# A change to a kernel

A Trainium2 kernel in raw Bass. Each change is traced through the code before it is run; then its result is given, and at the end why.

## The inputs

From the reference program:

~~~python
kernel_name = 'mk_xattn_ffn_d4_seqx_r4_ba49c8'
~~~

The reference program's inputs, by name, type and shape:

~~~text
x: float32 [2, 1024, 256]
ctx_1024: float32 [2, 77, 256]
L0_xattn_Wq: float32 [256, 1024]
L0_xattn_Wkv: float32 [256, 2048]
L0_xattn_Wo: float32 [1024, 256]
L0_xattn_ln1_w: float32 [256]
L0_xattn_ln1_b: float32 [256]
L0_xattn_ln2_w: float32 [256]
L0_xattn_ln2_b: float32 [256]
L0_ffn_Wg: float32 [256, 8]
L0_ffn_bg: float32 [8]
L0_ffn_W1: float32 [8, 256, 256]
L0_ffn_b1: float32 [8, 256]
L0_ffn_W2: float32 [8, 256, 256]
L0_ffn_b2: float32 [8, 256]
L1_xattn_Wq: float32 [256, 256]
L1_xattn_bq: float32 [256]
L1_xattn_Wkv: float32 [512, 256]
L1_xattn_bkv: float32 [512]
L1_xattn_Wo: float32 [256, 256]
L1_xattn_bo: float32 [256]
L1_ffn_router_w: float32 [8, 256]
L1_ffn_router_b: float32 [8]
L1_ffn_temperature: float32 [1]
L1_ffn_wg: float32 [8, 256, 512]
L1_ffn_wp: float32 [8, 256, 512]
L1_ffn_wo: float32 [8, 512, 256]
L2_xattn_wq: float32 [256, 256]
L2_xattn_bq: float32 [256]
L2_xattn_wk: float32 [256, 256]
L2_xattn_bk: float32 [256]
L2_xattn_wv: float32 [256, 256]
L2_xattn_bv: float32 [256]
L2_xattn_wo: float32 [256, 256]
L2_xattn_bo: float32 [256]
L2_ffn_ln1_w: float32 [256]
L2_ffn_ln2_w: float32 [256]
L2_ffn_wq: float32 [256, 256]
L2_ffn_wk: float32 [256, 256]
L2_ffn_wv: float32 [256, 256]
L2_ffn_wo: float32 [256, 256]
L2_ffn_gate_w: float32 [8, 256]
L2_ffn_w1: float32 [8, 512, 256]
L2_ffn_w2: float32 [8, 256, 512]
L2_ffn_w3: float32 [8, 512, 256]
L3_ffn_phi: float32 [256, 64, 32]
L3_ffn_W: float32 [64, 256, 256]
L3_ffn_b: float32 [64, 256]
~~~

## The kernel

This version passes the check below. Parts that the changes do not touch are left out, as marked.

~~~python
from contextlib import ExitStack
import concourse.bass as bass
from concourse import mybir
ALU = mybir.AluOpType
ACT = mybir.ActivationFunctionType
F32 = mybir.dt.float32
F32R = mybir.dt.float32r
U32 = mybir.dt.uint32
AX = mybir.AxisListType
P = 128
B = 2
S = 1024
T = B * S
D = 256
C = D // P
CTX = 77
BLK = 512
NBLK = T // BLK
TILES = T // P
EPS = 1e-5
# ... lines 21 to 35 stand in the diff
        self.semaphores = []
        stack.callback(self.clear)
    def clear(self):
        for s in self.semaphores:
            self.nc.gpsimd.sem_clear(s)
    def sb(self, name, shape, dt=F32):
        return self.stack.enter_context(self.nc.sbuf_tensor(f"{self.stage}_{name}", shape, dt))
    def psum(self, name="banks"):
        return self.stack.enter_context(self.nc.psum_tensor(f"{self.stage}_{name}", [P, 8, BLK], F32))
    def sem(self, name):
        self.semaphores.append(self.stack.enter_context(self.nc.semaphore(f"{self.stage}_{name}")))
        return self.semaphores[-1]
def load_stage(nc, stage, pairs):
    with ExitStack() as stack:
        loaded = Scope(nc, stack, stage).sem("loaded")
        with nc.Block() as block:
            @block.sync
            def _(sp):
                for dst, src in pairs:
                    sp.dma_start(dst, src).then_inc(loaded, 16)
# ... lines 56 to 61 stand in the diff
        squared = sc.sb("squared", [P, GROUP, C, BLK])
        logvar = sc.sb("logvar", [P, GROUP, BLK])
        rstd = sc.sb("rstd", [P, GROUP, BLK])
# ... lines 65 to 67 left out
        ps = sc.psum()
        mean_ready, centred_ready, squared_ready = sc.sem("mean_ready"), sc.sem("centred_ready"), sc.sem("squared_ready")
        var_ready, log_ready, rstd_ready = sc.sem("var_ready"), sc.sem("log_ready"), sc.sem("rstd_ready")
        log2_ready, rstd2_ready, scaled = sc.sem("log2_ready"), sc.sem("rstd2_ready"), sc.sem("scaled")
        normed, shifted = sc.sem("normed"), sc.sem("shifted")
# ... lines 73 to 76 left out
        with nc.Block() as block:
# ... lines 78 to 83 left out
            def _(pe):
                def mean(n):
# ... lines 86 to 92 left out
                for n in range(-AHEAD, len(jobs)):
# ... lines 94 to 97 left out
                    w = jobs[n][3]
                    pe.wait_ge(squared_ready, n + 1)
# ... lines 100 to 105 stand in the diff
                    dve.wait_ge(*small)
                for n in range(len(jobs)) if not rms else []:
                    src, dst, t0, w = jobs[n][:4]
                    dve.wait_ge(mean_ready, n + 1)
                    dve.tensor_tensor(centred(n), src[:, :, t0:t0 + w], ps[:, n, 0:w].unsqueeze(1).broadcast_to([P, C, w]),
                                      ALU.subtract).then_inc(centred_ready, 1)
                for n, (_, dst, t0, w, scale, _, also) in enumerate(jobs):
                    if also is not None:
                        dst2, scale2 = also
                        dve.wait_ge(rstd2_ready, n + 1)
                        for c in range(C):
                            dve.scalar_tensor_tensor(out=dst2[:, c, t0:t0 + w], in0=centred(n)[:, c], scalar=scale2[:, c:c + 1],
                                                     in1=rstd2[:, n, 0:w], op0=ALU.mult, op1=ALU.mult).then_inc(scaled, 1)
# ... lines 119 to 162 left out
def norm_jobs(src, dst, scale=None, shift=None, twice=False, also=None):
    return [(src, dst, n * BLK, BLK, scale, None if shift is None else (shift, twice), also) for n in range(NBLK)]
# ... lines 165 to 171 stand in the diff
    PIECE = KEYS // 3
    PW = PIECE + 1
    KT = S // P + 1
# ... lines 175 to 179 left out
    OTHER = [slice(DH, P), slice(0, DH)]
# ... lines 181 to 184 left out
    with ExitStack() as stack:
        sc = Scope(nc, stack, "A")
# ... lines 187 to 193 left out
        part_max = sc.sb("part_max", [P, UNITS, 3])
        nmax = sc.sb("nmax", [P, UNITS])
# ... lines 196 to 202 stand in the diff
            for j in range(2):
                pool.memset(k_two[AUX[j]:AUX[j] + 1, :, j, :].bitcast(F32), 1.0).then_inc(ones_set, 1)
# ... lines 205 to 214 left out
        ps = sc.psum()
# ... lines 216 to 218 left out
        s = {n: sc.sem(n) for n in names.split()}
# ... lines 220 to 223 left out
        def units(engine, body, prologue=None):
# ... lines 225 to 234 left out
        def _(sp):
            def load_in(pair):
                sp.dma_start(wqkv[:, :, :, :], w_qkv[pair].rearrange("o p t c n -> p (o t) c n")).then_inc(s["in_loaded"], 16)
            def load_out(pair):
                sp.dma_start(wo[:, :], w_o[pair].rearrange("o p n -> p (o n)")).then_inc(s["out_loaded"], 16)
            def send_rows(m, b):
                sp.wait_ge(s["rows_ready"], m + 1)
# ... lines 242 to 244 left out
            def pair_of_units(hp, pair, following):
# ... lines 246 to 251 left out
                send_rows(2 * hp + 1, 1)
                if following is not None:
# ... lines 254 to 266 stand in the diff
                for blk in range(2):
                    for c in range(C):
# ... lines 269 to 276 left out
            def project_k(m, b):
                if isinstance(m, int) and m < 2:
                    pe.wait_ge(s["q_lo"], 2 * m + 2)
                else:
                    pe.wait_ge(s["x_added"], 2 * m - 2)
# ... lines 282 to 309 left out
            def rows(m):
# ... lines 311 to 492 left out
                dve.tensor_copy(nmax_rows[:, :], ps[0:UNITS, 7, 0:P]).then_inc(s["rows_ready"], 1)
            def add(n, b, c):
                dve.wait_ge(s["y_ps"], 2 * n + c + 1)
                part = x[:, c, b * S:(b + 1) * S]
                dve.tensor_tensor(part, part, bank_pair(6), ALU.add).then_inc(s["x_added"], 1)
# ... lines 498 to 534 left out
def chain(engine, sem):
    count = [0]
    def step(instruction):
        count[0] += 1
        instruction.then_inc(sem, 1)
        engine.wait_ge(sem, count[0])
    return step
def top_experts(dve, step, order, score, left, index, keep, firsts, onehots, tops):
    wide = [P, TILES, E]
    for k, hot in enumerate(onehots):
# ... lines 545 to 550 left out
        if k + 1 < len(onehots):
            step(dve.tensor_scalar(keep[:, :, :], hot, -1.0, 1.0, ALU.mult, ALU.add))
            step(dve.tensor_tensor(index[:, :, :], score[:, :, :], keep[:, :, :], ALU.mult))
            step(dve.tensor_scalar(keep[:, :, :], hot, -3.0e38, None, ALU.mult))
            step(dve.tensor_tensor(left[:, :, :], index[:, :, :], keep[:, :, :], ALU.add))
def moe(nc, name, kind, func, hidden, pairs, consts, x, y, t, plus, norm):
# ... lines 557 to 565 stand in the diff
    RAWS = len(t["soft_raw_loaded"])
    w_rows = t[f"{name}_w"]
    ROW = w_rows.shape[1]
    W_IN, W_OUT = pairs * C * hidden, MC * D
    PIECE = 1024
    PIECES, IN_PIECES = (W_IN + W_OUT) // PIECE, -(-W_IN // PIECE)
    biased = ROW > W_IN + W_OUT
# ... lines 573 to 593 stand in the diff
            bias_t = sc.sb("router_b", [P, E])
            small.append((bias_t[:, :], t[f"{name}_router_b"]))
            bias = bias_t[:, :]
        if kind == "sinkhorn":
            temp_t = sc.sb("temperature", [P, 1])
            small.append((temp_t[:, :], t[f"{name}_temperature"]))
# ... lines 600 to 628 stand in the diff
        h_hi = sc.sb("h_hi", [P, 2, MC, SLOT], F32R)
        h_lo = sc.sb("h_lo", [P, 2, MC, SLOT], F32R)
# ... lines 631 to 684 stand in the diff
                pool.indirect_dma_start(out=raw[:, i % RAWS, :], out_offset=None, in_=w_rows,
                                        in_offset=bass.IndirectOffsetOnAxis(ap=row_of[:, i:i + 1], axis=0))\
                    .then_inc(raw_loaded[i % RAWS], 16)
            pool.memset(ones_n[:, :], 1.0).then_inc(s["ones_ready"], 1)
            if rounds:
                pool.wait_ge(s["maxima_ready"], 1)
                pool.partition_all_reduce(colv[:, 1, :], colv[:, 0, :], P, bass.bass_isa.ReduceOp.max).then_inc(s["maxima_all"], 1)
# ... lines 692 to 718 stand in the diff
        @block.tensor
        def _(pe):
            pe.wait_ge(small_loaded, 16 * len(small))
# ... lines 722 to 726 left out
            for n in range(TILES // 2):
# ... lines 728 to 732 left out
                if n >= 4:
                    pe.wait_ge(s["tok_ready"], n - 3)
                for k in range(2):
                    for c in range(C):
                        at = 2 * n + k
                        mm = pe.transpose(ps[:, 4 + n % 4, k * D + c * P:k * D + (c + 1) * P], y[:, c, at * P:(at + 1) * P],
                                          consts["ident"][:, :])
                mm.then_inc(s["tok_ps"], 1)
            for r in range(rounds):
                pe.wait_ge(s["sums_ready"], r + 1)
                pe.matmul(ps[:, 1, 0:G], consts["ones"][:, :], colv[:, 3, :], start=True, stop=True).then_inc(s["sums_all"], 1)
# ... lines 744 to 752 stand in the diff
                    for h in range(H):
                        mm = pe.transpose(ps[:, T_BANKS[i % 2], (c * H + h) * P:(c * H + h + 1) * P],
                                          tile_in[:, i % LOADS, h, c * P:(c + 1) * P], consts["ident"][:, :])
                mm.then_inc(s["turned_ps"], 1)
# ... lines 757 to 773 left out
            def out(i):
                pe.wait_ge(s["w_lo_ready"], PIECES * i + PIECES)
                pe.wait_ge(s["h_lo_ready"], QS * (i + 1))
                if i >= 2:
                    pe.wait_ge(s["z_ready"], i - 1)
                for h in range(H):
                    k = 0
                    for m in range(MC):
                        for part, w_part in ((h_hi, 0), (h_lo, 0), (h_hi, 1)):
                            mm = pe.matmul(ps[:, OUT_BANKS[i % 2], h * D:(h + 1) * D], part[:, i % 2, m, h * P:(h + 1) * P],
# ... lines 784 to 790 stand in the diff
                for q in range(QS):
# ... lines 792 to 794 left out
                if i + 2 < SLOTS:
# ... lines 796 to 810 stand in the diff
            step = chain(dve, s["dve_step"])
# ... lines 812 to 824 left out
            dve.wait_ge(small_loaded, 16 * len(small))
# ... lines 826 to 860 left out
            dve.sem_inc(s["hot_ready"], 1)
# ... lines 862 to 888 left out
            dve.tensor_scalar(row_of[:, :], row_f[:, :], part_c[:, 0:1], None, ALU.add).then_inc(s["rows_ready"], 1)
# ... lines 890 to 892 left out
            step(dve.scalar_tensor_tensor(out=base, in0=base, scalar=float(SLOT), in1=shift, op0=ALU.mult, op1=ALU.subtract))
            step(dve.tensor_tensor(place[:, :], cum[:, :], total, ALU.subtract))
            step(dve.tensor_tensor(place[:, :], place[:, :], before, ALU.add))
# ... lines 896 to 936 stand in the diff
            def w_lo(i, j):
                dve.wait_ge(s["w_hi_ready"], PIECES * i + j + 1)
                cells = slice(j * PIECE, (j + 1) * PIECE)
                dve.tensor_tensor(w_split[:, i % 2, 1, cells], raw[:, i % RAWS, cells], w_split[:, i % 2, 0, cells].bitcast(F32),
                                  ALU.subtract).then_inc(s["w_lo_ready"], 1)
            def multiply(i, q):
                n = QS * i + q
                dve.wait_ge(s["active_ready"], n + 1)
                bank = ps[:, 1 + pairs * (n % 2) + 1, :].rearrange("p (m n) -> p m n", m=QM)
                dve.tensor_tensor(active[:, n % 2], active[:, n % 2], bank, ALU.mult).then_inc(s["product_ready"], 1)
            def h_low(i, q):
                n = QS * i + q
                dve.wait_ge(s["h_hi_ready"], n + 1)
                cells = slice(QM * q, QM * q + QM)
                dve.tensor_tensor(h_lo[:, i % 2, cells], active[:, n % 2], h_hi[:, i % 2, cells].bitcast(F32),
                                  ALU.subtract).then_inc(s["h_lo_ready"], 1)
            def leave(i):
                dve.wait_ge(s["out_ps"], i + 1)
                if i >= ZS:
                    dve.wait_ge(z_stored[i % ZS], stored_before[i % ZS] + 16 * H * (i // ZS))
                bank = ps[:, (5, 6)[i % 2], :].rearrange("p (h d) -> p h d", h=H)
                if biased:
# ... lines 959 to 968 stand in the diff
                more = list(range(PIECES)) if i + 1 < SLOTS else []
# ... lines 970 to 978 left out
                for j in more[IN_PIECES:]:
# ... lines 980 to 995 stand in the diff
                act.wait_ge(s["act_asked"], n)
                act.activation(out, in_, f).then_inc(s["act_done"], 1)
            act.wait_ge(s["by_expert_ps"], 1)
            act.activation(logits_t[:, :], ps[:, 0, :], ACT.Copy).then_inc(s["by_expert_ready"], 1)
            for n in range(TILES // 2):
                act.wait_ge(s["tok_ps"], n + 1)
                act.activation(y_tok[:, 2 * n:2 * n + 2, 0:D], ps[:, 4 + n % 4, :].rearrange("p (k d) -> p k d", k=2),
                               ACT.Copy).then_inc(s["tok_ready"], 1)
# ... lines 1004 to 1007 left out
            def hi(i):
                act.wait_ge(s["turned_ps"], i + 1)
# ... lines 1010 to 1013 left out
            def w_hi(i, j):
# ... lines 1015 to 1018 left out
                cells = slice(j * PIECE, (j + 1) * PIECE)
                act.activation(w_split[:, i % 2, 0, cells], raw[:, i % RAWS, cells], ACT.Copy).then_inc(s["w_hi_ready"], 1)
            def activate(i, q):
# ... lines 1022 to 1025 left out
                bank = ps[:, 1 + pairs * (n % 2), :].rearrange("p (m n) -> p m n", m=QM)
                if biased:
                    for m in range(QM):
                        at = W_IN + W_OUT + QM * q + m
# ... lines 1030 to 1055 left out
def context_attention(nc, name, consts, x, y, ctx, t):
    DH = 16
# ... lines 1058 to 1066 left out
    with ExitStack() as stack:
        sc = Scope(nc, stack, name)
# ... lines 1069 to 1091 left out
        ps = sc.psum()
# ... lines 1093 to 1097 left out
        Q, ROWS = "q", "rows"
# ... lines 1099 to 1103 left out
        def rows_of(r):
            return slice(RG * r, RG * r + RG)
        def half_of(h):
# ... lines 1107 to 1280 left out
            def add(blk, c):
                dve.wait_ge(s["y_ps"], C * blk + c + 1)
                part = x[:, c, blk * BLK:(blk + 1) * BLK]
                dve.scalar_tensor_tensor(out=part, in0=ps[:, y_bank(blk, c), :], scalar=out_bias[:, c:c + 1], in1=part,
                                         op0=ALU.add, op1=ALU.add).then_inc(s["x_added"], 1)
# ... lines 1286 to 1316 left out
def self_attention(nc, consts, h, r, t):
    GROUPS, NH, DH = 4, 4, 16
    HR = P // 2
    KT = S // P
# ... lines 1321 to 1326 left out
    den, y_out, both, spread, value, piece, now, rows = "den", "y", "both", "spread", "value", "piece", "now", "rows"
# ... lines 1328 to 1367 left out
        sc = Scope(nc, stack, "F1")
# ... lines 1369 to 1383 left out
        raw = sc.sb("raw", [P, S])
# ... lines 1385 to 1388 left out
        ps = sc.psum()
# ... lines 1390 to 1393 left out
        def rows_of(hd):
            return slice(HR * (hd % 2), HR * (hd % 2) + HR)
# ... lines 1396 to 1653 left out
def align_stage(nc, consts, x, y, ctx, t):
    CK = 16
    W = S // CK
    SLOTS = CTX + CK - 1
    PAD = CK - 1
    ROWS = CTX + 2 * PAD
    LANES = 32 * B
# ... lines 1661 to 1670 left out
    with ExitStack() as whole:
# ... lines 1672 to 1679 left out
            norm = sc.sb("norm", [CTX, B])
# ... lines 1681 to 1756 left out
        with ExitStack() as stack:
            sc = Scope(nc, stack, "G2")
            move = sc.sb("move", [LANES, 2, SLOTS + 1, W + 1])
            left = sc.sb("left", [LANES, SLOTS + 1, W + 1])
# ... lines 1761 to 1800 left out
            def _(dve):
# ... lines 1802 to 1830 left out
                for i, n in enumerate(reversed(range(SLOTS))):
# ... lines 1832 to 1835 left out
                    cells = bass.AP(row.tensor, row.offset, [list(row.ap[0]), [1, 2], [1, W]])
# ... lines 1837 to 1847 left out
                    dve.tensor_tensor(part, part, ps[:, C * n:C * n + C, :], ALU.add).then_inc(s["x_added"], 1)
# ... lines 1849 to 1861 left out
def slots_stage(nc, consts, x, y, t, phi, phi_loaded, out):
    N, PS = 64, 32
    SL = N * PS
    Q = SL // BLK
    TB = S // P
    G = SL // P
    GE = P // PS
    assert G == TILES
    slots_dram = nc.dram_tensor("slots", [B, P, C, SL], F32).ap()
    with ExitStack() as outer:
        oc = Scope(nc, outer, "H")
        y_tok = oc.sb("y_tok", [P, TILES, D])
# ... lines 1874 to 1886 left out
        with ExitStack() as stack:
# ... lines 1888 to 1911 left out
            def _(pe):
# ... lines 1913 to 1919 left out
                                              y[:, c, tile * P:(tile + 1) * P], consts["ident"][:, :])
                    mm.then_inc(s["turned_ps"], 1)
                def gather(n):
                    q, m = steps[n]
                    pe.wait_ge(s["dispatch_ready"], B * n + B)
                    if n == 0:
                        pe.wait_ge(s["turned"], TURNS)
                    if m == 0 and q:
                        pe.wait_ge(s["staged_ready"], B * q)
                    for b in range(B):
                        for c in range(C):
                            mm = pe.matmul(ps[:, 4 + C * b + c, :], y_tok[:, b * TB + m, c * P:(c + 1) * P],
                                           dispatch[:, n % 2, b, :], start=m == 0, stop=m == TB - 1)
                    mm.then_inc(s["slots_ps"], 1)
# ... lines 1934 to 1961 left out
            def _(dve):
                def stage_out(q, b):
                    dve.wait_ge(s["slots_ps"], TB * (q + 1))
                    to = staged[:, b]
                    if q == Q - 1:
                        to = slots[b][:, :, q * BLK:(q + 1) * BLK]
# ... lines 1968 to 2001 left out
        with ExitStack() as stack:
# ... lines 2003 to 2016 left out
            def _(sp):
                def load(i):
                    if i >= RING:
                        sp.wait_ge(s["experts_ps"], i - RING + 1)
                        sp.wait_ge(s["made_ready"], B * (i - RING + 1))
                    if i:
                        sp.dma_start(w[i % RING][:, :, :, :], t["H_w"][order[i]]).then_inc(w_loaded[i % RING], 16)
                    sp.dma_start(bias[:, i % RING, :], t["H_b"][order[i]]).then_inc(bias_loaded[i % RING], 16)
                load(0)
                for q in range(Q - 1):
                    load(q + 1)
                    for b in range(B):
                        cells = (slice(None), slice(None), slice(q * BLK, (q + 1) * BLK))
# ... lines 2030 to 2092 left out
        with ExitStack() as stack:
            sc = Scope(nc, stack, "H3")
            RING = 4
            BT = BLK // P
            HALVES = S // BLK
# ... lines 2098 to 2111 left out
            def _(sp):
                for blk in range(NBLK):
                    sp.wait_ge(s["x_added"], blk + 1)
                    cells = (slice(None), slice(None), slice(blk * BLK, (blk + 1) * BLK))
# ... lines 2116 to 2130 left out
                def add(b):
                    dve.wait_ge(s["used"], HALVES * G * (b + 1))
                    for half in range(HALVES):
                        blk = b * HALVES + half
                        part = x[:, :, blk * BLK:(blk + 1) * BLK]
                        dve.tensor_tensor(part, part, ps[:, C * blk:C * blk + C, :], ALU.add).then_inc(s["x_added"], 1)
# ... lines 2137 to 2149 left out
            def _(pe):
                for n, (b, g, half) in enumerate(parts):
# ... lines 2152 to 2154 left out
                    for c in range(C):
                        bank = ps[:, C * (b * HALVES + half) + c, :]
                        hi, lo = (made[:, m % (RING // 2), low, c, :] for low in range(2))
                        pe.matmul(bank, hi, share[:, n % RING, 0, :], start=g == 0, stop=False)
                        pe.matmul(bank, hi, share[:, n % RING, 1, :], start=False, stop=False)
                        mm = pe.matmul(bank, lo, share[:, n % RING, 0, :], start=False, stop=g == G - 1)
                    mm.then_inc(s["used"], 1)
# ... lines 2162 to 2168 stand in the diff
        x = sc.sb("x", [P, C, T])
# ... lines 2170 to 2178 stand in the diff
        with ExitStack() as layer:
# ... lines 2180 to 2187 stand in the diff
            small = [(consts["mean"][:, :], t["c_mean"]), (consts["eps"][:, :], t["c_eps"])] \
                + [(v[:, :], t["L0_xattn_" + k]) for k, v in lnw.items()]
            loads = [(*small[0], small_loaded)] + [(x[x_block(n)], t["x"][x_block(n)], x_loaded[n]) for n in range(NBLK)] \
                + [(dst, src, small_loaded) for dst, src in small[1:]] + [(ctx[:, :, :], t["ctx"], ctx_loaded)] \
                + [(consts[n][:, :], t["c_" + n], ctx_loaded) for n in ("ident", "ones")]
            arrivals = [[(small_loaded, 16 * len(small)), (x_loaded[n], 16)] for n in range(NBLK)] + [[(ctx_loaded, 48)]]
            jobs = norm_jobs(x, y, scale=lnw["ln2_w"], shift=lnw["ln2_b"], twice=True) \
                + [(ctx, ctx_n, 0, B * CTX, lnw["ln1_w"], (lnw["ln1_b"], False), None)]
# ... lines 2196 to 2202 stand in the diff
        moe(nc, "D", "sinkhorn", ACT.Relu, 2 * D, 2, consts, x, y, t, [y],
            lambda early: norm_stage(nc, "nD", consts, norm_jobs(x, y), early=early))
        context_attention(nc, "E", consts, x, y, ctx, t)
        with ExitStack() as layer:
            ls = Scope(nc, layer, "F0")
            r = ls.sb("r", [P, C, T])
            lnw = {k: ls.sb(k, [P, C]) for k in ("ln1_w", "ln2_w")}
            lnw_loaded = ls.sem("lnw_loaded")
# ... lines 2211 to 2217 left out
        with ExitStack() as layer:
            ls = Scope(nc, layer, "H0")
# ... lines 2220 to 2223 left out
def lay_out(np, i):
    def feat(a):
        return a.T.reshape(-1, P, a.shape[0]).transpose(1, 0, 2)
    def rows(w):
# ... lines 2228 to 2232 left out
    def everywhere(v):
        return np.broadcast_to(v, (P,) + v.shape)
# ... lines 2235 to 2239 left out
    t = {"x": feat(i["x"].reshape(T, D)), "ctx": feat(i["ctx_1024"].reshape(B * CTX, D)),
         "c_mean": np.full((P, P), 1.0 / D, np.float32), "c_ident": np.eye(P, dtype=np.float32),
         "c_ones": np.ones((P, P), np.float32), "c_eps": everywhere(np.array([EPS, EPS * EPS], np.float32)),
         "c_before": np.triu(np.ones((P, P), np.float32), 1), "c_part": np.arange(P, dtype=np.float32).reshape(P, 1),
         "c_slots": everywhere(np.arange(0, T, SLOT, dtype=np.float32)),
# ... lines 2245 to 2250 stand in the diff
    wq, wkv = i["L0_xattn_Wq"], i["L0_xattn_Wkv"]
    stacked = np.stack([wq, wkv[:, :1024], wkv[:, 1024:]])
# ... lines 2253 to 2285 left out
    place = np.zeros((P, 4, 2, P), np.float32)
# ... lines 2287 to 2325 left out
~~~

## The check

Each version is built for the chip and then run in the instruction-level simulator with its race detector on. The run must end, and the outputs must be finite and agree with the reference within bounds. A version can fail by a data race, a semaphore race, a deadlock, NaN or inf, wrong values, a read of memory that it has not written, or a refusal by the build. The simulator fills memory that was never written with NaN and refuses most reads of bytes that still belong to an earlier tile.

## Change 1, to the kernel above

~~~diff
--- before.py
+++ after.py
@@ -21,15 +21,9 @@
 E = 8
 SLOT = 256
 MOE_CHOICES = {"B": 1, "D": 2, "F": 2}
-ROUTE = {1: 1, 2: 5}
 def slots_of(choices):
     return (choices * T + E * (SLOT - 1)) // SLOT
 SLOTS_MAX = slots_of(2)
-def zero_rows(engine, cells, zeros, zeroed):
-    flat = cells.rearrange("(p r) d -> p (r d)", p=P)
-    run = max(n for n in range(1, BLK + 1) if flat.shape[1] % n == 0)
-    cells = flat.rearrange("p (k n) -> p k n", n=run)
-    engine.dma_start(cells, zeros[:, 0:run].unsqueeze(1).broadcast_to(list(cells.shape))).then_inc(zeroed, 16)
 class Scope:
     def __init__(self, nc, stack, stage):
         self.nc, self.stack, self.stage = nc, stack, stage
@@ -56,6 +50,7 @@
                 sp.wait_ge(loaded, 16 * len(pairs))
 def norm_stage(nc, stage, consts, jobs, rms=False, early=(), arrivals=None, small=None, meanwhile=None):
     GROUP = 5
+    FILLING = 8
     assert len(jobs) <= GROUP
     with ExitStack() as stack:
         sc = Scope(nc, stack, stage)
@@ -100,6 +95,8 @@
                     for c in range(C):
                         mm = pe.matmul(ps[:, n, 0:w], consts["mean"][:, :], squared[:, n, c, 0:w], start=c == 0, stop=c == C - 1)
                     mm.then_inc(var_ready, 1)
+                for _ in range(FILLING):
+                    pe.matmul(ps[:, GROUP, :], consts["mean"][:, :], squared[:, 0, 0, :], start=True, stop=True)
             @block.vector
             def _(dve):
                 if small:
@@ -165,7 +162,7 @@
 def wait(engine, semaphore, value):
     if not isinstance(value, int) or value > 0:
         engine.wait_ge(semaphore, value)
-def latent_attention(nc, consts, x, a, ctx_n, w_qkv, w_o, t, zeros, slots_zeroed, norm):
+def latent_attention(nc, consts, x, a, ctx_n, w_qkv, w_o, norm):
     HP = 8
     DH = 64
     KEYS = S + CTX
@@ -196,7 +193,6 @@
         nmax_rows = sc.sb("nmax_rows", [UNITS, P], F32R)
         zeroed, ones_set, in_loaded, out_loaded = (sc.sem(n) for n in "zeroed ones_set in_loaded out_loaded".split())
         def clear(pool):
-            pool.memset(zeros[:, :], 0.0)
             for buf in (k_two, q_two, k_one):
                 pool.memset(buf[:, :, :, :].bitcast(F32), 0.0).then_inc(zeroed, 1)
             pool.wait_ge(zeroed, 3)
@@ -254,13 +250,9 @@
                     send_rows(2 * hp + 2, 0)
             send_rows(0, 0)
             pair_of_units(0, None, slice(1, 2))
-            zero_rows(sp, t["scratch_D_in"], zeros, slots_zeroed)
             with sp.Fori(1, HP - 1) as hp:
                 pair_of_units(hp, bass.ds(hp, 1), bass.ds(hp + 1, 1))
             pair_of_units(HP - 1, slice(HP - 1, HP), None)
-            zero_rows(sp, t["scratch_B_in"], zeros, slots_zeroed)
-            zero_rows(sp, t["scratch_F_in"], zeros, slots_zeroed)
-            sp.wait_ge(slots_zeroed, 16 * len(MOE_CHOICES))
         @block.tensor
         def _(pe):
             def project(operand, b):
@@ -557,9 +549,7 @@
     K = 1 if kind == "top1" else 2
     KT = K * TILES
     N = E * KT
-    SLOTS, XC = slots_of(K), ROUTE[K]
-    DW = D + XC
-    FIRST_EXPERT, SWAP, OTHER = D, slice(D + 1, D + 3), slice(D + 3, D + 5)
+    SLOTS = slots_of(K)
     MOST = T // SLOT
     G = B * E
     MC = hidden // P
@@ -573,21 +563,25 @@
     QM = 2
     QS = MC // QM
     H = SLOT // P
-    GATHERS, ZS, LOADS = 2, 3, 3
+    HALVES = SLOTS * H
+    ZS, LOADS = 3, len(t["soft_tile_loaded"])
+    MARK_RUNS = 4
+    RUN = KT // MARK_RUNS
+    ROUND = 12582912.0
     BT = BLK // P
     ER = P // NBLK
     rounds = 3 if kind == "sinkhorn" else 0
     wide = [P, TILES, E]
-    slots_dram, made_dram = t[f"scratch_{name}_in"], t[f"scratch_{name}_out"]
+    y_dram, made_dram = t[f"scratch_{name}_in"], t[f"scratch_{name}_out"]
     with ExitStack() as stack:
         sc = Scope(nc, stack, name)
         router_w = sc.sb("router_w", [P, C, ER])
         order = sc.sb("order", [P, E])
         tri = sc.sb("tri", [P, P])
         steps_c, tiles_c, part_c = sc.sb("steps_c", [P, MOST]), sc.sb("tiles_c", [P, SLOTS]), sc.sb("part_c", [P, 1])
-        token_c, slot_c = sc.sb("token_c", [P, TILES]), sc.sb("slot_c", [P, SLOTS, H])
+        token_c, slot_c, count_c = sc.sb("token_c", [P, TILES]), sc.sb("slot_c", [P, HALVES]), sc.sb("count_c", [P, P])
         small = [(router_w[:, :, :], t[f"{name}_router_w"]), (order[:, :], t["c_order"]), (tri[:, :], t["c_before"]),
-                 (token_c[:, :], t["c_token"]), (slot_c[:, :, :], t["c_slot"][:, 0:SLOTS * H].rearrange("p (i h) -> p i h", h=H)),
+                 (token_c[:, :], t["c_token"]), (slot_c[:, :], t["c_slot"][:, 0:HALVES]), (count_c[:, :], t["c_count"]),
                  (steps_c[:, :], t["c_slots"][:, 0:MOST]), (tiles_c[:, :], t["c_tiles"][:, 0:SLOTS]), (part_c[:, :], t["c_part"])]
         bias = temperature = None
         if f"{name}_router_b" in t:
@@ -600,29 +594,32 @@
             temperature = temp_t[:, 0:1]
         small_loaded = sc.sem("small_loaded")
         norm([(dst, src, small_loaded) for dst, src in small])
-        logits_t = sc.sb("logits_t", [P, BLK])
-        score, left, index, keep, expd = (sc.sb(n, wide) for n in ("score", "left", "index", "keep", "expd"))
-        hot = sc.sb("hot", [P, E, K, TILES])
-        rowv = sc.sb("rowv", [P, 10, TILES])
-        colv = sc.sb("colv", [P, 5, G])
-        temp = sc.sb("temp", [P, 2])
-        ones_n = sc.sb("ones_n", [P, N])
-        cum, place = sc.sb("cum", [P, N]), sc.sb("place", [P, N])
-        per_e = sc.sb("per_e", [P, 5, E])
-        fits = sc.sb("fits", [P, E, MOST])
-        over = sc.sb("over", [P, SLOTS, E])
-        expert_f, row_f = sc.sb("expert_f", [P, SLOTS]), sc.sb("row_f", [P, SLOTS])
         row_of = sc.sb("row_of", [P, SLOTS], U32)
-        slot_f = sc.sb("slot_f", [P, KT])
-        slot_of = sc.sb("slot_of", [P, KT], U32)
-        group_expert = sc.sb("group_expert", [P, SLOTS])
-        choice = sc.sb("choice", [P, SLOTS, H, 1])
-        route = sc.sb("route", [P, SLOTS, H, 2])
-        dest_of = sc.sb("dest_of", [P, SLOTS, H], U32)
-        y_tok = sc.sb("y_tok", [P, TILES, DW])
+        dest_of, token_of = sc.sb("dest_of", [P, HALVES], U32), sc.sb("token_of", [P, HALVES], U32)
+        gate_of = sc.sb("gate_of", [P, SLOTS, H, 1])
+        y_tok = sc.sb("y_tok", [P, TILES, D])
         raw = sc.sb("raw", [P, RAWS, ROW])
         w_split = sc.sb("w_split", [P, 2, 2, PIECES * PIECE], F32R)
-        tile_in = sc.sb("tile_in", [P, LOADS, H, DW])
+        with ExitStack() as routing:
+            rs = Scope(nc, routing, name)
+            logits_t = rs.sb("logits_t", [P, BLK])
+            score, left, index, keep, expd = (rs.sb(n, wide) for n in ("score", "left", "index", "keep", "expd"))
+            hot = rs.sb("hot", [P, E, K, TILES])
+            rowv = rs.sb("rowv", [P, 10, TILES])
+            colv = rs.sb("colv", [P, 5, G])
+            temp = rs.sb("temp", [P, 2])
+            ones_n = rs.sb("ones_n", [P, N])
+            cum, place = rs.sb("cum", [P, N]), rs.sb("place", [P, N])
+            per_e = rs.sb("per_e", [P, 5, E])
+            fits = rs.sb("fits", [P, E, MOST])
+            over = rs.sb("over", [P, SLOTS, E])
+            expert_f, row_f = rs.sb("expert_f", [P, SLOTS]), rs.sb("row_f", [P, SLOTS])
+            slot_f = rs.sb("slot_f", [P, KT])
+            half_of = rs.sb("half_of", [P, 3, KT])
+            row_in, own = rs.sb("row_in", [P, KT]), rs.sb("own", [P, KT])
+            in_row, in_half = rs.sb("in_row", [P, KT, P]), rs.sb("in_half", [P, KT, K, HALVES])
+            dest_f, back_f, token_f = (rs.sb(n, [P, HALVES]) for n in ("dest_f", "back_f", "token_f"))
+        tile_in = sc.sb("tile_in", [P, LOADS, H, D])
         y_hi = sc.sb("y_hi", [P, 2, C, SLOT], F32R)
         y_lo = sc.sb("y_lo", [P, 2, C, SLOT], F32R)
         active = sc.sb("active", [P, 2, QM, SLOT])
@@ -631,54 +628,49 @@
         z = sc.sb("z", [P, ZS, H, D])
         ps = sc.psum()
         names = """by_expert_ps by_expert_ready logits_ps dve_step act_asked act_done maxima_ready maxima_all sums_ready sums_all
-                   ones_ready tok_ps tok_ready hot_ready prefix_ps rows_ready slots_ready plus_added
+                   ones_ready tok_ps tok_ready hot_ready prefix_ps rows_ready y_stored marked table_ps tokens_ready plus_added
                    turned_ps hi_ready lo_ready w_hi_ready w_lo_ready hidden_ps active_ready product_ready
-                   h_hi_ready h_lo_ready out_ps z_ready chosen swapped routed dest_ready back_ps x_added"""
+                   h_hi_ready h_lo_ready out_ps z_ready dest_ready summed back_ps x_added"""
         s = {n: sc.sem(n) for n in names.split()}
         raw_loaded, raw_before = t["soft_raw_loaded"], [16 * n for n in t["soft_fetches"]]
-        scattered, scattered_before = t["soft_scattered"], 16 * t["soft_scatters"][0]
+        tile_loaded, loaded_before = t["soft_tile_loaded"], [16 * n for n in t["soft_gathers"]]
         z_stored, stored_before = t["soft_z_stored"], [16 * n for n in t["soft_stores"]]
         for n in range(RAWS):
             t["soft_fetches"][n] += len(range(n, SLOTS, RAWS))
-        t["soft_scatters"][0] += KT
+        for n in range(LOADS):
+            t["soft_gathers"][n] += H * len(range(n, SLOTS, LOADS))
         for n in range(ZS):
             t["soft_stores"][n] += H * len(range(n, SLOTS, ZS))
-        tile_loaded = [sc.sem(f"tile_loaded{n}") for n in range(LOADS)]
         back_loaded = [sc.sem(f"back_loaded{n}") for n in range(NBLK)]
         product_ready = s["product_ready"] if pairs == 2 else s["active_ready"]
         hot_flat = hot[:, :, :, :].rearrange("p e k t -> p (e k t)")
         hots = [hot[:, :, k, :].rearrange("p e t -> p t e") for k in range(K)]
-        taken = y_tok[:, :, 0:D]
+        spent = raw[:, :, :].rearrange("p r w -> p (r w)")[:, 0:(K - 1) * TILES * D].rearrange("p (n d) -> p n d", d=D)
         block = stack.enter_context(nc.Block())
         def weight_in(i, which, pair, c, m):
             at = (pair * C + c) * hidden + m * P
             return w_split[:, i % 2, which, at:at + P]
         def weight_out(i, which, m):
             return w_split[:, i % 2, which, W_IN + m * D:W_IN + (m + 1) * D]
-        def rows_of(dram, i):
-            return dram[i * SLOT:(i + 1) * SLOT, :].rearrange("(h p) d -> p h d", p=P)
+        def taken(g, k):
+            at = (g * K + k) * BT
+            return (y_tok[:, at:at + BT, :] if at < TILES else spent[:, at - TILES:at - TILES + BT, :])
         def stored_count(n):
             return stored_before[n] + 16 * H * len(range(n, SLOTS, ZS))
         def from_tokens(g, k):
             return made_dram[k * T + g * BLK:k * T + (g + 1) * BLK, :].rearrange("(n p) d -> p n d", p=P)
         @block.sync
         def _(sp):
-            def load(i):
-                if i >= LOADS:
-                    sp.wait_ge(s["turned_ps"], i - LOADS + 1)
-                    sp.wait_ge(s["dest_ready"], i - LOADS + 1)
-                sp.dma_start(tile_in[:, i % LOADS], rows_of(slots_dram, i)).then_inc(tile_loaded[i % LOADS], 16)
-            sp.wait_ge(scattered, scattered_before + 16 * KT)
-            for i in range(SLOTS):
-                load(i)
+            for g in range(NBLK):
+                sp.wait_ge(s["tok_ready"], BT // 2 * (g + 1))
+                sp.dma_start(y_dram[g * BLK:(g + 1) * BLK, :].rearrange("(n p) d -> p n d", p=P),
+                             y_tok[:, g * BT:(g + 1) * BT, :]).then_inc(s["y_stored"], 16)
+            sp.wait_ge(s["y_stored"], 16 * NBLK)
             for n in range(ZS):
                 sp.wait_ge(z_stored[n], stored_count(n))
             for g in range(NBLK):
-                if g >= GATHERS:
-                    sp.wait_ge(s["back_ps"], g - GATHERS + 1)
                 for k in range(K):
-                    at = ((g % GATHERS) * K + k) * BT
-                    sp.dma_start(taken[:, at:at + BT, :], from_tokens(g, k)).then_inc(back_loaded[g], 16)
+                    sp.dma_start(taken(g, k), from_tokens(g, k)).then_inc(back_loaded[g], 16)
         @block.gpsimd
         def _(pool):
             def fetch(i):
@@ -692,27 +684,33 @@
             pool.wait_ge(s["rows_ready"], 1)
             for i in range(RAWS - 1):
                 fetch(i)
-            pool.wait_ge(s["slots_ready"], 1)
-            pool.wait_ge(s["tok_ready"], TILES // 2)
-            for k in range(K):
-                for n in range(TILES):
-                    if k * TILES + n == KT // 2:
-                        fetch(RAWS - 1)
-                    pool.indirect_dma_start(out=slots_dram, in_=y_tok[:, n, :], in_offset=None,
-                                            out_offset=bass.IndirectOffsetOnAxis(ap=slot_of[:, k * TILES + n:k * TILES + n + 1], axis=0))\
-                        .then_inc(scattered, 16)
+            def gather(i):
+                if i >= LOADS:
+                    pool.wait_ge(s["turned_ps"], i - LOADS + 1)
+                for h in range(H):
+                    at = i * H + h
+                    pool.indirect_dma_start(out=tile_in[:, i % LOADS, h, :], out_offset=None, in_=y_dram,
+                                            in_offset=bass.IndirectOffsetOnAxis(ap=token_of[:, at:at + 1], axis=0))\
+                        .then_inc(tile_loaded[i % LOADS], 16)
+            pool.wait_ge(s["y_stored"], 16 * NBLK)
+            pool.wait_ge(s["tokens_ready"], 1)
+            for i in range(LOADS):
+                gather(i)
+            fetch(RAWS - 1)
+            pool.wait_ge(s["dest_ready"], 1)
             def store(i):
                 pool.wait_ge(s["z_ready"], i + 1)
-                pool.wait_ge(s["dest_ready"], i + 1)
                 for h in range(H):
+                    at = i * H + h
                     pool.indirect_dma_start(out=made_dram, in_=z[:, i % ZS, h, :], in_offset=None,
-                                            out_offset=bass.IndirectOffsetOnAxis(ap=dest_of[:, i, h:h + 1], axis=0))\
+                                            out_offset=bass.IndirectOffsetOnAxis(ap=dest_of[:, at:at + 1], axis=0))\
                         .then_inc(z_stored[i % ZS], 16)
             for i in range(RAWS, SLOTS):
                 pool.wait_ge(s["w_lo_ready"], PIECES * (i - RAWS + 1))
                 if biased:
                     pool.wait_ge(s["z_ready"], i - RAWS + 1)
                 fetch(i)
+                gather(i)
                 store(i - RAWS)
             for i in range(SLOTS - RAWS, SLOTS):
                 store(i)
@@ -744,9 +742,14 @@
             pe.wait_ge(s["hot_ready"], 1)
             pe.matmul(ps[:, 2, 0:N], tri[:, :], hot_flat, start=True, stop=True)
             pe.matmul(ps[:, 3, 0:N], consts["ones"][:, :], hot_flat, start=True, stop=True).then_inc(s["prefix_ps"], 1)
+            for r in range(KT):
+                pe.wait_ge(s["marked"], r // RUN + 1)
+                mm = pe.matmul(ps[:, 2, 0:K * HALVES], in_row[:, r, :], in_half[:, r, :, :].rearrange("p k n -> p (k n)"),
+                               start=r == 0, stop=r == KT - 1)
+            mm.then_inc(s["table_ps"], 1)
             T_BANKS, OUT_BANKS = (0, 7), (5, 6)
             def turn(i):
-                pe.wait_ge(tile_loaded[i % LOADS], 16 * (i // LOADS + 1))
+                pe.wait_ge(tile_loaded[i % LOADS], loaded_before[i % LOADS] + 16 * H * (i // LOADS + 1))
                 if i >= 2:
                     pe.wait_ge(s["lo_ready"], i - 1)
                 for c in range(C):
@@ -784,7 +787,6 @@
                                            weight_out(i, w_part, m), start=k == 0, stop=k == 3 * MC - 1)
                             k += 1
                 mm.then_inc(s["out_ps"], 1)
-            pe.wait_ge(s["slots_ready"], 1)
             for i in range(2):
                 turn(i)
             for i in range(SLOTS):
@@ -796,15 +798,16 @@
                     turn(i + 2)
             out(SLOTS - 1)
             for g in range(NBLK):
-                pe.wait_ge(back_loaded[g], 16 * K)
+                if K == 1:
+                    pe.wait_ge(back_loaded[g], 16)
+                else:
+                    pe.wait_ge(s["summed"], g + 1)
                 if g >= 2:
                     pe.wait_ge(s["x_added"], g - 1)
                 for n in range(BT):
                     for c in range(C):
-                        for k in range(K):
-                            at = ((g % GATHERS) * K + k) * BT + n
-                            mm = pe.matmul(ps[:, 1 + C * (g % 2) + c, n * P:(n + 1) * P], taken[:, at, c * P:(c + 1) * P],
-                                           consts["ident"][:, :], start=k == 0, stop=k == K - 1)
+                        mm = pe.transpose(ps[:, 1 + C * (g % 2) + c, n * P:(n + 1) * P], taken(g, 0)[:, n, c * P:(c + 1) * P],
+                                          consts["ident"][:, :])
                 mm.then_inc(s["back_ps"], 1)
         @block.vector
         def _(dve):
@@ -896,41 +899,43 @@
             step(dve.tensor_tensor(by_e(place[:, :]), by_e(place[:, :]), base.unsqueeze(2).broadcast_to([P, E, KT]), ALU.add))
             step(dve.tensor_tensor(place[:, :], place[:, :], hot_flat, ALU.mult))
             step(dve.tensor_reduce(slot_f[:, :], place[:, :].rearrange("p (e r) -> p r e", e=E), AX.X, ALU.add))
-            dve.wait_ge(s["tok_ready"], TILES // 2)
+            step(dve.tensor_scalar(half_of[:, 0, :], slot_f[:, :], 1.0 / P, 0.5 / P - 0.5, ALU.mult, ALU.add))
+            step(dve.tensor_scalar(half_of[:, 1, :], half_of[:, 0, :], ROUND, None, ALU.add))
+            step(dve.tensor_scalar(half_of[:, 2, :], half_of[:, 1, :], -ROUND, None, ALU.add))
+            step(dve.scalar_tensor_tensor(out=row_in[:, :], in0=half_of[:, 2, :], scalar=float(-P), in1=slot_f[:, :],
+                                          op0=ALU.mult, op1=ALU.add))
             for k in range(K):
-                to = y_tok[:, :, D] if K == 1 else rowv[:, 5 + k, :]
-                step(dve.scalar_tensor_tensor(out=to, in0=token_c[:, :], scalar=float((k - K) * T),
-                                              in1=slot_f[:, k * TILES:(k + 1) * TILES], op0=ALU.add, op1=ALU.subtract))
-            if K == 2:
-                step(dve.tensor_copy(y_tok[:, :, FIRST_EXPERT], rowv[:, 7, :]))
-                for k, (to_first, to_other) in enumerate(((rowv[:, 5, :], rowv[:, 6, :]), (rowv[:, 3, :], rowv[:, 4, :]))):
-                    step(dve.tensor_tensor(y_tok[:, :, D + 1 + k], to_first, to_other, ALU.subtract))
-                    step(dve.tensor_copy(y_tok[:, :, D + 3 + k], to_other))
-            dve.tensor_copy(slot_of[:, :], slot_f[:, :]).then_inc(s["slots_ready"], 1)
-            step(dve.tensor_scalar(group_expert[:, :], expert_f[:, :], -1.0, float(E), ALU.mult, ALU.add))
-            for n in range(NBLK):
+                cells = slice(k * TILES, (k + 1) * TILES)
+                step(dve.scalar_tensor_tensor(out=own[:, cells], in0=token_c[:, :], scalar=float((k - K) * T),
+                                              in1=slot_f[:, cells], op0=ALU.add, op1=ALU.subtract))
+            gates = rowv[:, 3:5, :].rearrange("p k n -> p (k n)")
+            for n in range(MARK_RUNS):
+                cells = slice(n * RUN, (n + 1) * RUN)
+                at_half = [P, RUN, HALVES]
+                step(dve.tensor_tensor(in_half[:, cells, 0, :], count_c[:, 0:HALVES].unsqueeze(1).broadcast_to(at_half),
+                                       half_of[:, 2, cells].unsqueeze(2).broadcast_to(at_half), ALU.is_equal))
+                if K == 2:
+                    step(dve.tensor_tensor(in_half[:, cells, 1, :], in_half[:, cells, 0, :],
+                                           gates[:, cells].unsqueeze(2).broadcast_to(at_half), ALU.mult))
+                step(dve.tensor_tensor(in_half[:, cells, 0, :], in_half[:, cells, 0, :],
+                                       own[:, cells].unsqueeze(2).broadcast_to(at_half), ALU.mult))
+                dve.tensor_tensor(in_row[:, cells, :], count_c[:, :].unsqueeze(1).broadcast_to([P, RUN, P]),
+                                  row_in[:, cells].unsqueeze(2).broadcast_to([P, RUN, P]), ALU.is_equal).then_inc(s["marked"], 1)
+            def find_rows():
+                dve.wait_ge(s["table_ps"], 1)
+                step(dve.scalar_tensor_tensor(out=dest_f[:, :], in0=ps[:, 2, 0:HALVES], scalar=float(K * T), in1=slot_c[:, :],
+                                              op0=ALU.add, op1=ALU.add))
+                step(dve.tensor_scalar(back_f[:, :], dest_f[:, :], float(T), float(-T), ALU.is_ge, ALU.mult))
+                step(dve.tensor_tensor(token_f[:, :], dest_f[:, :], back_f[:, :], ALU.add))
+                dve.tensor_scalar(token_of[:, :], token_f[:, :], float(T - 1), None, ALU.min).then_inc(s["tokens_ready"], 1)
+                if K == 2:
+                    step(dve.tensor_copy(gate_of[:, :, :, 0].rearrange("p i h -> p (i h)"), ps[:, 2, HALVES:2 * HALVES]))
+                dve.tensor_copy(dest_of[:, :], dest_f[:, :]).then_inc(s["dest_ready"], 1)
+            def add_more(n):
                 cells = (slice(None), slice(None), slice(n * BLK, (n + 1) * BLK))
                 for more in plus:
                     dve.tensor_tensor(x[cells], x[cells], more[cells], ALU.add).then_inc(s["plus_added"], 1)
-            def find_rows(i):
-                dve.wait_ge(tile_loaded[i % LOADS], 16 * (i // LOADS + 1))
-                rows = tile_in[:, i % LOADS]
-                if K == 1:
-                    own = rows[:, :, D]
-                else:
-                    dve.tensor_scalar(choice[:, i], rows[:, :, FIRST_EXPERT:FIRST_EXPERT + 1], group_expert[:, i:i + 1], None,
-                                      ALU.is_equal).then_inc(s["chosen"], 1)
-                    dve.wait_ge(s["chosen"], i + 1)
-                    dve.tensor_tensor(route[:, i], rows[:, :, SWAP], choice[:, i].broadcast_to([P, H, 2]),
-                                      ALU.mult).then_inc(s["swapped"], 1)
-                    dve.wait_ge(s["swapped"], i + 1)
-                    dve.tensor_tensor(route[:, i], route[:, i], rows[:, :, OTHER], ALU.add).then_inc(s["routed"], 1)
-                    dve.wait_ge(s["routed"], i + 1)
-                    own = route[:, i, :, 0]
-                dve.scalar_tensor_tensor(out=dest_of[:, i, :], in0=own, scalar=float(K * T), in1=slot_c[:, i, :],
-                                         op0=ALU.add, op1=ALU.add).then_inc(s["dest_ready"], 1)
             def lo(i):
-                find_rows(i)
                 dve.wait_ge(s["hi_ready"], i + 1)
                 dve.tensor_tensor(y_lo[:, i % 2], ps[:, (0, 7)[i % 2], :].rearrange("p (c n) -> p c n", c=C),
                                   y_hi[:, i % 2].bitcast(F32), ALU.subtract).then_inc(s["lo_ready"], 1)
@@ -959,10 +964,11 @@
                     extra = raw[:, i % RAWS, W_IN + W_OUT + MC:ROW].unsqueeze(1).broadcast_to([P, H, D])
                     left = dve.tensor_tensor(z[:, i % ZS], bank, extra, ALU.add)
                 else:
-                    left = dve.tensor_tensor(z[:, i % ZS], bank, route[:, i, :, 1:2].broadcast_to([P, H, D]), ALU.mult)
+                    left = dve.tensor_tensor(z[:, i % ZS], bank, gate_of[:, i, :, :].broadcast_to([P, H, D]), ALU.mult)
                 left.then_inc(s["z_ready"], 1)
             for j in range(PIECES):
                 w_lo(0, j)
+            find_rows()
             lo(0)
             lo(1)
             for i in range(SLOTS):
@@ -980,16 +986,25 @@
                     w_lo(i + 1, j)
                 if i + 2 < SLOTS:
                     lo(i + 2)
+                if 1 <= i <= NBLK:
+                    add_more(i - 1)
             leave(SLOTS - 1)
             def add(g):
                 dve.wait_ge(s["back_ps"], g + 1)
                 part = x[:, :, g * BLK:(g + 1) * BLK]
                 dve.tensor_tensor(part, part, ps[:, 1 + C * (g % 2):1 + C * (g % 2) + C, :], ALU.add).then_inc(s["x_added"], 1)
-            for g in range(NBLK):
-                add(g)
-            dve.wait_ge(s["x_added"], NBLK)
+            def sum_up(g):
+                dve.wait_ge(back_loaded[g], 16 * K)
+                dve.tensor_tensor(taken(g, 0), taken(g, 0), taken(g, 1), ALU.add).then_inc(s["summed"], 1)
             if plus:
                 dve.wait_ge(s["plus_added"], NBLK * len(plus))
+            for g in range(NBLK):
+                if K == 2:
+                    sum_up(g)
+                if g:
+                    add(g - 1)
+            add(NBLK - 1)
+            dve.wait_ge(s["x_added"], NBLK)
         @block.scalar
         def _(act):
             def answer(n, out, in_, f):
@@ -2162,7 +2177,7 @@
 def program(nc, t, out):
     t = dict(t)
     for name, K in MOE_CHOICES.items():
-        t[f"scratch_{name}_in"] = nc.dram_tensor(f"moe_in_{name}", [slots_of(K) * SLOT, D + ROUTE[K]], F32).ap()
+        t[f"scratch_{name}_in"] = nc.dram_tensor(f"moe_in_{name}", [T, D], F32).ap()
         t[f"scratch_{name}_out"] = nc.dram_tensor(f"moe_out_{name}", [K * T + slots_of(K) * SLOT, D], F32).ap()
     with ExitStack() as stack:
         sc = Scope(nc, stack, "g")
@@ -2170,9 +2185,9 @@
         y = sc.sb("y", [P, C, T])
         ctx = sc.sb("ctx", [P, C, B * CTX])
         t["soft_raw_loaded"] = [sc.sem(f"raw_loaded{n}") for n in range(3)]
-        t["soft_scattered"] = sc.sem("scattered")
+        t["soft_tile_loaded"] = [sc.sem(f"tile_loaded{n}") for n in range(3)]
         t["soft_z_stored"] = [sc.sem(f"z_stored{n}") for n in range(3)]
-        t["soft_fetches"], t["soft_scatters"], t["soft_stores"] = [0, 0, 0], [0], [0, 0, 0]
+        t["soft_fetches"], t["soft_gathers"], t["soft_stores"] = [0, 0, 0], [0, 0, 0], [0, 0, 0]
         names = ["mean", "ident", "ones"]
         consts = {n: sc.sb(n, [P, P]) for n in names}
         consts["eps"] = sc.sb("eps", [P, 2])
@@ -2180,8 +2195,7 @@
             ls = Scope(nc, layer, "A0")
             ctx_n = ls.sb("ctx_n", [P, C, B * CTX])
             lnw = {k: ls.sb(k, [P, C]) for k in ("ln1_w", "ln1_b", "ln2_w", "ln2_b")}
-            zeros = ls.sb("zeros", [P, BLK])
-            slots_zeroed, small_loaded, ctx_loaded = ls.sem("slots_zeroed"), ls.sem("small_loaded"), ls.sem("ctx_loaded")
+            small_loaded, ctx_loaded = ls.sem("small_loaded"), ls.sem("ctx_loaded")
             x_loaded = [ls.sem(f"x_loaded{n}") for n in range(NBLK)]
             def x_block(n):
                 return slice(None), slice(None), slice(n * BLK, (n + 1) * BLK)
@@ -2196,7 +2210,7 @@
             def latents_norm(early, meanwhile):
                 norm_stage(nc, "nA", consts, jobs, early=loads + early, arrivals=arrivals,
                            small=(small_loaded, 16 * len(small)), meanwhile=meanwhile)
-            latent_attention(nc, consts, x, y, ctx_n, t["A_wqkv"], t["A_wo"], t, zeros, slots_zeroed, latents_norm)
+            latent_attention(nc, consts, x, y, ctx_n, t["A_wqkv"], t["A_wo"], latents_norm)
         moe(nc, "B", "top1", ACT.Gelu, D, 1, consts, x, y, t, [],
             lambda early: norm_stage(nc, "nB", consts, norm_jobs(x, y), early=early))
         context_attention(nc, "C", consts, x, y, ctx, t)
@@ -2245,6 +2259,7 @@
          "c_tiles": everywhere(np.arange(SLOTS_MAX, dtype=np.float32)),
          "c_token": np.arange(T, dtype=np.float32).reshape(TILES, P).T,
          "c_slot": np.arange(SLOTS_MAX * SLOT, dtype=np.float32).reshape(-1, P).T,
+         "c_count": everywhere(np.arange(P, dtype=np.float32)),
          "c_order": everywhere(np.arange(E, 0, -1, dtype=np.float32))}
     for k in ("ln1_w", "ln1_b", "ln2_w", "ln2_b"):
         t["L0_xattn_" + k] = column(i["L0_xattn_" + k])
~~~

### Trace

1. Hunks in order.
- `ROUTE` and `zero_rows` go.
- `norm_stage` gains 8 filler matmuls into PSUM bank 5.
- `latent_attention` loses `t`, `zeros` and `slots_zeroed`.
- `moe` constants: `HALVES`, `RUN`, `ROUND`; `LOADS` now comes from three global semaphores.
- `count_c` is added; the routing buffers move to an inner stack that closes before `tile_in` is allocated.
- SP writes `y_tok` to `y_dram` and loads results through `taken(g, k)`.
- Pool gathers tiles by `token_of`; the scatter goes.
- PE builds a table in bank 2; the return path uses transposes.
- DVE computes `half_of`, `in_row`, `in_half`, `find_rows`, `add_more`, `sum_up`.
- `program` and `lay_out` resize the scratch and add `c_count`.

2. Filler: `pe.matmul(ps[:, GROUP, :], ... squared[:, 0, 0, :])`. Jobs use banks 0 to 4 at most, so the printed lines leave bank 5 alone. `squared` job 0 was waited for by `pe.wait_ge(squared_ready, n + 1)`; the printed first jobs are 512 wide, so the whole row is written. The fillers carry no increment. Can they outlive the stage? In this stage only the end of `nc.Block()` orders them against a new owner of those bytes. The printed lines do not show what it drains, so a residual risk stays. A later PE write of bank 5 follows in PE program order, which the Trainium skill's tensor engine page gives for matmuls.

3. Slot arithmetic. K=1: SLOTS=(2048+2040)//256=15, HALVES=30. K=2: 6136//256=23, HALVES=46. For slot = 128q+r, `half_of[0]` = q + (r+0.5)/128 - 0.5, always within 0.4961 of q. Adding 12582912 rounds to q, and subtracting gives q exactly. `row_in` = r. Slot 127: 0.9922+0.0039-0.5=0.496, giving 0. Slot 128: 0.504, giving 1. Correct.

4. Table. `own` = token+(k-K)T-slot. PE sums in_row^T · in_half over 16 or 32 runs, and each slot has at most one contributor. `dest_f` = own+KT+slot = token+kT. An empty slot gives KT+slot, below the K*T+SLOTS*256 rows. `back_f` subtracts T when dest >= T, which gives the token for k=1. Empty slots are clamped by `min` to 2047, so the gather stays inside [T, D]. Their results go to rows nobody loads, and their gate is 0 for K=2. `gates` takes rowv rows 3 and 4, which the old code paired with own rows 5 and 6, so the order (k, tile) agrees with `slot_f`.

5. DVE dependencies in the mark loop. Each `in_half` write is a `step`, so the gate multiply reads a finished `is_equal`, and the in-place multiply by `own` follows it. `in_row` increments `marked`. PE waits r//RUN+1: K=1 has RUN 4, r=0 waits 1, r=7 waits 2, r=15 waits 4. K=2 has RUN 8, r=31 waits 4. All four are produced. The width 92 fits bank 2. The prefix sums in bank 2 were consumed by stepped DVE operations before the first mark, so the overwrite is ordered.

6. Is bank 2 reused for hidden results before `find_rows` reads it? Hidden matmuls need `y_lo`, and `lo(0)` comes after `find_rows()` on DVE, whose PSUM reads are steps. The wait itself is in omitted lines. The old code needed the same operand.

7. PE lost `wait_ge(s["slots_ready"], 1)`, which also covered ACT's read of bank 7. Now `turn(1)` into bank 7 waits `tile_loaded`, fed by a gather after `y_stored` 64. SP issues its last store after `tok_ready` 8. That chain covers all token-bank reads.

8. Aliasing, K=2, bytes per partition from the start of the routing area. The small buffers end at 11808, `in_row` at 28192, `in_half` at 39968, `dest_f` at 40152, `token_f` at 40536. The new owners: `tile_in` 0 to 6144, `y_hi` to 10240, `y_lo` to 14336, `active` to 18432, `h_hi` to 26624, `h_lo` to 34816, `z` to 40960. `tile_in` covers logits, scores, `hot` and part of `rowv`. Gather 0 waits `tokens_ready`, which follows every DVE read of them and `table_ps`. After `tokens_ready` only `dest_f` is still read; it sits under `z` slot 2, first written by DVE's own `leave(2)`.

9. K=1: the small buffers end at 9056, `in_row` at 17248, `in_half` at 19168, `dest_f` at 19288. `h_hi` spans 18432 to 22528, so ACT writes over `dest_f`. Is that ordered after `tensor_copy(dest_of, dest_f)`? The copy precedes `lo(0)` on DVE, a strict FIFO engine per the Trainium skill's tensor engine page. `lo_ready` precedes the hidden matmul, which precedes ACT's activation. `tile_in`, `y_hi` and `y_lo` end at 14336, below `dest_f`. The suspicion closes. In space, the two groups overlap instead of adding; `count_c` adds 512 bytes.

10. Gather semaphores. Each tile adds 32: tile 0 waits before+32, tile 3 before+64 on index 0. `gather(3)` waits `turned_ps` 1, so one round at a time is in flight and only full counts are waited for. K=2 issues 16, 16 and 14 DMAs per index, which equals `H * len(range(n, SLOTS, LOADS))`.

11. Deadlock at start. Pool fetches weights 0 and 1, then waits for `tokens_ready`. DVE runs `w_lo(0, j)` before `find_rows()`, so it needs ACT's `w_hi(0, j)`, which needs fetch 0, already issued. If ACT did `hi(0)` before `w_hi(0, ...)`, a cycle would form through `turned_ps`. The calling order in ACT is omitted. DVE's mirror order is `w_lo(0)` then `lo(0)`; the order stays open.

12. Middle trip, biased, tile 6. `fetch(6)` waits `z_ready` 4, that is `leave(3)`. Then `gather(6)` waits `turned_ps` 4. PE does `turn(6)` at the end of trip 4. By then `out(3)` must be issued; its placement is within the omitted lines, between the hidden work and `turn(i + 2)`. DVE's `leave(3)` needs only `out_ps` 4 and `store(0)`, which Pool issued after `gather(3)`. DVE's `lo(6)` comes at the end of trip 4, behind it. No cycle in what is printed. The last trip i=14 fetches, gathers and stores 11, and 12 to 14 follow.

13. Return path. `taken(g, k)` for K=2: g=0 uses tiles 0 and 4, g=1 8 and 12, g=2 `spent` 0 and 4, g=3 `spent` 8 and 12; `spent` holds 16 tiles, 4096 of at least 3*3072 floats. SP waits all `z_stored`, hence every raw weight read is over. `y_tok` was stored under `y_stored`. DVE order is sum 0, sum 1, add 0, sum 2, add 1, sum 3, add 2, add 3. PE g=2 waits `summed` 3 and `x_added` 1, both reachable. For K=1 `spent` is the empty slice 0:0, never used; whether the builder accepts forming it is not shown.

14. `add_more(i - 1)` runs for i=1 to 4 on `x`, which the printed lines of this stage touch only on DVE. `wait_ge(s["plus_added"], ...)` precedes every `add`. The removed zero fills have no reader left, since unfilled rows are no longer loaded.

15. Weighing. No fault is established. The riskiest new access is ACT's `h_hi` over `dest_f` with K=1, closed by `lo(0)` following the `dest_of` copy. Leftover risks are the unincremented fillers, the empty slice, and ACT's omitted order. The forecast is a pass.

Verdict before the run: it passes the check (chance of passing: 77 in 100).

### Result

The version passed the check. It also gave the right result on a Trainium2 chip.

## Why change 1 passed

A near version produced NaN or inf:

~~~text
NonfiniteError: moe_out_B has 8192 nan elements, 6.25%
~~~

From that version to this one:

~~~diff
--- before.py
+++ after.py
@@ -568,5 +568,5 @@
     MARK_RUNS = 4
     RUN = KT // MARK_RUNS
-    ROUND = 8388608.0
+    ROUND = 12582912.0
     BT = BLK // P
     ER = P // NBLK
~~~

The split of a slot into half and row is the fragile spot. For `slot_f` = 128q + r, `half_of[:, 0, :]` is q + (r + 0.5)/128 - 0.5, which is negative when q = 0 and r < 64. Adding `ROUND` gives an integer only if fp32 spacing is 1 on both sides of the constant. At 12582912 = 1.5 * 2^23 it is. Just below 8388608 = 2^23 the spacing is 0.5.

In the near version, slots 0 to 31 give values from -0.496 to -0.254, which round to -0.5. `ALU.is_equal` against `count_c` then matches no half. Those 32 slots look empty, so `dest_f` becomes K*T + slot and the tokens' own rows of `made_dram` are never written. That makes 32 * 256 = 8192 NaN elements, the count in the message. As 6.25% it is of 131072 elements, likely one 512-row load by `from_tokens`. This fp32 arithmetic follows from the code and the number format, and the message confirms the count.

The other new risk, routing buffers sharing bytes with `tile_in` to `z`, is held by `tokens_ready` before the gathers and by `lo(0)` following the `dest_of` copy.

The trace in hindsight. The forecast was right. Step 3 holds the deciding line: "Adding 12582912 rounds to q". It tried slots 127 and 128 but no negative value, and did not say why that constant has unit spacing on both sides, so the real risk was closed thinly; the last step named the `h_hi` over `dest_f` overlap as riskiest instead.

Steps 6, 11 and 12 rested in part on left-out lines, and step 2 on what the block's end drains. The result settles for this build and these inputs that the fillers, the empty `spent` slice for K = 1 and ACT's order cause no failure.

To carry over. When a change rounds in fp32 by adding and subtracting a large constant, test the smallest and any negative input: 2^23 has half-unit spacing just below it, while 1.5 * 2^23 has unit spacing on both sides.
